# Causal multi-head attention between two half-weighted mixture-of-experts feed-forward passes

A Trainium2 kernel in raw Bass, and a series of changes to it. Each change is traced through the code, then its result is given.

Weight loads are issued and constants prepared in a first block; a second block then runs one software pipeline on the compute engines, with fixed steps at both ends and a loop in between. A step runs attention for batch `b`, the eight experts of feed-forward tile `cur`, and preparation for tile `nxt`. For each expert the tensor engine computes the hidden layer into `b_z`, the scalar engine applies `relu` into `hh` and `hf`, Pool writes the fp16 remainder into `hl`, the tensor engine forms `b_y`, and the vector engine adds it, weighted, to `x`. Side work shares the two PSUM banks `b_ring`, handed out by `s_free` and announced by `s_ring_a` to the scalar engine or `s_ring_d` to the vector engine. Most semaphores are counters: a waiter waits for 1 and then decrements.

## The inputs

The reference program's inputs, by name, type and shape:

~~~text
L0_attn_x: float32 [32, 256, 128]
L0_attn_q_proj: float32 [128, 128]
L0_attn_k_proj: float32 [128, 128]
L0_attn_v_proj: float32 [128, 128]
L0_attn_out_proj: float32 [128, 128]
L0_ffn_gate_W: float32 [128, 8]
L0_ffn_W1: float32 [8, 128, 256]
L0_ffn_b1: float32 [8, 256]
L0_ffn_W2: float32 [8, 256, 128]
L0_ffn_b2: float32 [8, 128]
~~~

## The kernel

This version passes the check below. Parts that the changes do not touch are left out, as marked.

~~~python
import concourse.bass as bass
from concourse import mybir
from contextlib import ExitStack
fp32 = mybir.dt.float32
fp16 = mybir.dt.float16
bf16 = mybir.dt.bfloat16
ALU = mybir.AluOpType
ACT = mybir.ActivationFunctionType
AX = mybir.AxisListType
P = 128
NB, SEQ, D = 32, 256, 128
SB = SEQ // P
NBLK = NB * SB
E, HID = 8, 256
HC = HID // P
TB = 4
TT = TB * P
NT = NBLK // TB
H, HD = 16, 8
NG, NR = 4, 4
SLOT = 3 * HD
EPS = 1e-5
SCALE = 1.0 / float(HD) ** 0.5
WS = 8.0
BIG = -1.0e30
def ds(start, size):
    return bass.ds(start, size)
class Step:
    def __init__(self, b, par, cur, nxt, load, tail=True, here=True, maxima=True, proj=True, settle=False,
                 second=False, first_of_loop=False, opening=0):
        self.b, self.par, self.cur, self.nxt, self.load = b, par, cur, nxt, load
        self.tail, self.here, self.maxima, self.proj, self.settle = tail, here, maxima, proj, settle
        self.second, self.first_of_loop, self.opening = second, first_of_loop, opening
def fixed_steps(i):
    out = []
    for b in (2 * i, 2 * i + 1):
        even = b % 2 == 0
        cur, nxt = (i + 2, i - 1) if even else (i - 1, i + 3)
        out.append(Step(b, b % 2, cur if 0 <= cur < NT else None, nxt if 0 <= nxt < NT else None, not even,
                        tail=1 <= b <= NB, here=0 <= b < NB, maxima=-1 <= b < NB - 1, proj=-2 <= b < NB - 2,
                        settle=b >= NB - 1, second=not even))
    return out
def loop_steps(i):
    return [Step(i * 2, 0, i + 2, i - 1, False, first_of_loop=True),
            Step(i * 2 + 1, 1, i - 1, i + 3, True, second=True)]
def run_all(eng, step):
    none = dict(tail=False, here=False, maxima=False, proj=False)
    step(Step(-4, 0, None, 0, True, opening=1, **none))
    step(Step(-3, 1, 0, 1, True, opening=2, **none))
    for i in range(-1, 1):
        for st in fixed_steps(i):
            step(st)
    with eng.Fori(1, NT - 3) as i:
        for st in loop_steps(i):
            step(st)
    for i in range(NT - 3, NT + 1):
        for st in fixed_steps(i):
            step(st)
def build(nc, x_in, q_proj, k_proj, v_proj, out_proj, gate_w, w1_in, b1_in, w2_in, b2_in, out):
# ... lines 60 to 62 left out
    with ctx:
        def sb(name, shape, dt):
            return ctx.enter_context(nc.sbuf_tensor(name, shape, dt))
        def sem(name):
            return ctx.enter_context(nc.semaphore(name))
# ... lines 68 to 73 left out
        w1 = [sb(f"w1_{k}", [P, E * HID], fp16) for k in ("hi", "lo")]
        w2f = sb("w2f", [P, E * HC * D], fp32)
        w2 = [sb(f"w2_{k}", [P, E * HC * D], fp16) for k in ("hi", "lo")]
        b1r = sb("b1r", [E * HC, P], fp32)
        b1 = sb("b1", [P, E * HC], fp32)
        b2f = sb("b2f", [96, D], fp32)
        b2 = sb("b2", [96, D], fp16)
# ... lines 81 to 85 left out
        SLOTS = {"qh": (0, 1), "ql": (2,), "kh": (0, 2), "kl": (1,)}
# ... lines 87 to 100 left out
        cwT = sb("cwT", [96, TT], fp16)
        hf = [sb(f"hf{i}", [P, HC, TT], fp32) for i in range(2)]
        hh = [sb(f"hh{i}", [P, HC, TT], fp16) for i in range(2)]
        hl = [sb(f"hl{i}", [P, HC, TT], fp16) for i in range(2)]
        spare = sb("spare", [P, 4], fp32)
        a_stats = sb("a_stats", [P, SB, 6], fp32)
# ... lines 107 to 119 left out
        cT = sb("cT", [P, SEQ], fp32)
        rden = sb("rden", [P, SB, NG], fp32)
        cn = sb("cn", [P, SB, D], fp32)
        cnT = sb("cnT", [P, SEQ], fp32)
        ps = [ctx.enter_context(nc.psum_tensor(f"bank{i}", [P, 512], fp32)) for i in range(8)]
        b_z, b_y, b_ring, b_s, b_pv = ps[0:2], ps[2], ps[3:5], ps[5:7], ps[7]
        s_xin = sem("x_loaded")
        s_store = sem("x_final")
        s_out = sem("x_stored")
        s_var = sem("var")
        s_rstd = sem("rstd")
        s_xn = sem("xn")
        s_xTh = sem("xTh")
        s_shift = sem("shift")
        s_exp = sem("exp")
        s_cw = sem("cw")
        s_z = sem("z")
        s_hf = sem("hf")
        s_h = sem("h")
        s_y = sem("y")
        s_acc = sem("acc")
        s_avar = sem("a_var")
        s_arstd = sem("a_rstd")
        s_axn = sem("a_xn")
        s_ring_a = sem("ring_a")
        s_ring_d = sem("ring_d")
        s_free = [sem(f"free{i}") for i in range(2)]
        s_qkh = sem("qkh")
        s_marr = sem("marr")
        s_s = sem("s")
        s_e = sem("e")
        s_p = sem("p")
        s_pv = sem("pv")
        s_cT = sem("cT")
        s_ct = sem("ct")
        s_cn = sem("cn")
# ... lines 156 to 166 left out
        with nc.Block() as block:
            @block.sync
            def _(sp):
                sp.dma_start(x[:, 0:TT].rearrange("p (k d) -> p k d", d=D), xin_v[:, 0:TB, :]).then_inc(s_xin, 16)
                for dst, src in ((b1r, b1_in.rearrange("e (c p) -> (e c) p", p=P)), (gw, gate_w)):
                    sp.dma_start(dst[:], src).then_inc(w_in[2], 16)
                sp.dma_start(w1f[:].rearrange("d (e h) -> d e h", e=E),
                             w1_in.rearrange("e d h -> d e h")).then_inc(w_in[0], 16)
                sp.wait_ge(s_zero, 1)
                for k in range(3):
                    sp.dma_start(b2f[32 * k:32 * k + E, :], b2_in).then_inc(w_in[2], 16)
                sp.dma_start(w2f[:].rearrange("p (n o) -> p n o", o=D),
                             w2_in.rearrange("e (c p) o -> p (e c) o", p=P)).then_inc(w_in[1], 16)
                for dst, src in ((wq, q_proj), (wk, k_proj), (wv, v_proj), (wo, out_proj)):
                    sp.dma_start(dst[:], src).then_inc(w_in[3], 16)
                sp.wait_ge(s_xin, 16)
                sp.wait_ge(w_in[2], 80)
            @block.gpsimd
            def _(pool):
                nc.gpsimd.memset(ident[:], 0.0)
                nc.gpsimd.memset(mask[:], 0.0).then_inc(s_izero, 1)
                nc.gpsimd.memset(neg_half[:], -0.5)
                for e in range(E):
                    nc.gpsimd.memset(order[:, :, e], float(E - e))
                pool.wait_ge(s_izero, 1)
                nc.gpsimd.affine_select(out=ident[:], in_=ident[:], compare_op=ALU.not_equal, fill=1.0, base=0,
                                        pattern=[[-1, P]], channel_multiplier=1).then_inc(s_ident, 1)
                nc.gpsimd.affine_select(out=mask[:], in_=mask[:], compare_op=ALU.is_ge, fill=BIG, base=0,
                                        pattern=[[0, NG], [-1, P]], channel_multiplier=1)
            @block.tensor
            def _(pe):
                pe.wait_ge(s_ident, 1)
                pe.wait_ge(w_in[2], 80)
                nc.tensor.transpose(ps[0][:, 0:E * HC], b1r[:], ident[0:E * HC, 0:E * HC]).then_inc(s_b1, 1)
            @block.scalar
            def _(act):
                act.wait_ge(w_in[0], 16)
                nc.scalar.activation(w1[0][:], w1f[:], ACT.Copy, scale=WS).then_inc(s_wh[0], 1)
            @block.vector
            def _(dve):
                nc.vector.memset(b2f[:], 0.0).then_inc(s_zero, 1)
                nc.vector.memset(cw3[:], 0.0)
                nc.vector.memset(marr[:], 0.0)
                for i in range(2):
                    nc.vector.memset(va[i][:], 0.0)
                for k in sel:
                    last = nc.vector.memset(sel[k][:], 0.0)
                last.then_inc(s_own, 1)
                dve.wait_ge(s_own, 1)
                dve.sem_inc(s_own, -1)
                for i in range(2):
                    nc.vector.memset(va[i][:, :, :, HD:HD + 1], 1.0)
                dve.wait_ge(s_ident, 1)
                nc.vector.reduce_sum(kones[:], ident[:].rearrange("p (i r) -> p i r", r=32)[:, :, SLOT], AX.X)
                nc.vector.tensor_copy(ident_b[:], ident[:])
                nc.vector.tensor_copy(ident_h[:], ident[:]).then_inc(s_dve, 1)
                dve.wait_ge(s_dve, 1)
                dve.sem_inc(s_dve, -1)
                for k, slots in SLOTS.items():
                    for g in range(NG):
                        for s in slots:
                            nc.vector.tensor_copy(sel[k][:, g, :, s, :],
                                                  ident_h[:, 32 * g:32 * g + 32].rearrange("p (i d) -> p i d", d=HD))
                dve.wait_ge(s_b1, 1)
                nc.vector.tensor_scalar(b1[:], ps[0][:, 0:E * HC], WS, None, ALU.mult)
                nc.vector.tensor_scalar(b2[:], b2f[:], WS * WS, None, ALU.mult).then_inc(s_own, 1)
                dve.wait_ge(s_own, 1)
                nc.vector.scalar_tensor_tensor(out=b2[64:96, :], in0=b2f[64:96, :], scalar=WS * WS,
                                               in1=b2[64:96, :], op0=ALU.mult, op1=ALU.subtract)
        with nc.Block() as block:
            @block.sync
            def _(sp):
                with sp.Fori(1, NT) as t:
                    sp.wait_ge(s_xin, t * 16)
                    sp.dma_start(x[:, ds(t * TT, TT)].rearrange("p (k d) -> p k d", d=D),
                                 xin_v[:, ds(t * TB, TB), :]).then_inc(s_xin, 16)
                sp.wait_ge(s_store, 1)
                sp.sem_inc(s_store, -1)
                with sp.Fori(0, NT) as t:
                    sp.wait_ge(s_store, 1)
                    sp.sem_inc(s_store, -1)
                    sp.dma_start(out_v[:, ds(t * TB, TB), :],
                                 x[:, ds(t * TT, TT)].rearrange("p (k d) -> p k d", d=D)).then_inc(s_out, 16)
                sp.wait_ge(s_out, NT * 16)
            @block.tensor
            def _(pe):
                def first_product(par, e):
                    for c in range(HC):
                        pe.wait_ge(s_h, 1)
                        pe.sem_inc(s_h, -1)
                        w = slice(e * HID + c * P, e * HID + (c + 1) * P)
                        nc.tensor.matmul(b_z[c][:, :], w1[0][:, w], xTh[par][:], start=True, stop=False)
                        nc.tensor.matmul(b_z[c][:, :], w1[0][:, w], xTl[par][:], start=False, stop=False)
                        nc.tensor.matmul(b_z[c][:, :], w1[1][:, w], xTh[par][:],
                                         start=False, stop=True).then_inc(s_z, 1)
                def second_product(e, followed, final):
                    if not followed:
                        pe.wait_ge(s_h, HC)
                    pe.wait_ge(s_acc, 1)
                    pe.sem_inc(s_acc, -1)
                    if final:
                        pe.sem_inc(s_store, 1)
                    for j in range(TB):
                        o, t = b_y[:, j * P:(j + 1) * P], slice(j * P, (j + 1) * P)
                        for c in range(HC):
                            w = slice((e * HC + c) * D, (e * HC + c + 1) * D)
                            nc.tensor.matmul(o, hh[e % 2][:, c, t], w2[0][:, w], start=(c == 0), stop=False)
                            nc.tensor.matmul(o, hh[e % 2][:, c, t], w2[1][:, w], start=False, stop=False)
                            last = nc.tensor.matmul(o, hl[e % 2][:, c, t], w2[0][:, w],
                                                    start=False, stop=(c == HC - 1))
                    last.then_inc(s_y, 1)
                def blocks(bank, n=SB):
                    return [b_ring[bank][:, j * P:(j + 1) * P] for j in range(n)]
                def f_tr():
                    pe.wait_ge(s_xn, 1)
# ... lines 282 to 294 left out
                def f_cwT():
# ... lines 296 to 303 left out
                    last.then_inc(s_ring_a, 1)
                def f_bias():
                    pe.wait_ge(s_free[1], 1)
                    pe.sem_inc(s_free[1], -1)
                    for j, o in enumerate(blocks(1, TB)):
                        last = nc.tensor.matmul(o, cwT[:, j * P:(j + 1) * P], b2[:], start=True, stop=True)
                    last.then_inc(s_ring_d, 1)
# ... lines 311 to 325 left out
                def a_stack(u):
                    bank, i, half = 1 - u % 2, u % 2, u // 2
                    pe.wait_ge(s_free[bank], 1)
                    pe.sem_inc(s_free[bank], -1)
                    for g in range(2):
                        o = b_ring[bank][:, g * SEQ:(g + 1) * SEQ]
                        hi, lo = (sel[k][:, 2 * half + g].rearrange("p i s d -> p (i s d)")
                                  for k in (("qh", "ql"), ("kh", "kl"))[i])
                        nc.tensor.matmul(o, hi, qkh[:, i, :], start=True, stop=False)
                        last = nc.tensor.matmul(o, lo, qkl[:, i, :], start=False, stop=True)
                    last.then_inc(s_ring_a, 1)
# ... lines 337 to 342 left out
                def a_max(par, r, part, bank):
                    pe.wait_ge(s_free[bank], 1)
                    pe.sem_inc(s_free[bank], -1)
                    rows = slice(32 * r, 32 * r + 32)
                    o = b_ring[bank]
                    for n, g in enumerate(range(NG) if part == 0 else (2 * part - 2, 2 * part - 1)):
                        if part == 0:
                            nc.tensor.matmul(o[:, n * P:(n + 1) * P], qs[par][rows, g, 0:P], ks[par][rows, g, 0:P],
                                             start=True, stop=False, tile_position=(32 * r, 0),
                                             skip_group_check=True)
                        else:
                            nc.tensor.matmul(o[:, n * SEQ:(n + 1) * SEQ], qs[par][rows, g, P:SEQ],
                                             ks[par][rows, g, :], start=True, stop=False,
                                             tile_position=(32 * r, 0), skip_group_check=True)
                    if part == 0:
                        o, m = o[:, :], mask[:].rearrange("p i k -> p (i k)")
                    else:
                        o, m = o[:, :].rearrange("p (i k) -> p i k", k=SEQ)[:, :, P:SEQ], mask[:, 0:2, :]
                    nc.tensor.matmul(o, ident_b[:], m, start=False, stop=True,
                                     skip_group_check=True).then_inc(s_ring_d, 1)
                def a_m(u):
                    if u == 0:
                        pe.wait_ge(s_marr, 1)
                        pe.sem_inc(s_marr, -1)
                    pe.wait_ge(s_free[u], 1)
                    pe.sem_inc(s_free[u], -1)
                    for g in range(2):
                        for j in range(SB):
                            o = b_ring[u][:, g * SEQ + j * P:g * SEQ + (j + 1) * P]
                            last = nc.tensor.matmul(o, marr[:, j, 2 * u + g].rearrange("p i r -> p (i r)"),
                                                    ident_h[:], start=True, stop=True)
                    last.then_inc(s_ring_d, 1)
                def a_scores(par, r, part):
                    pe.wait_ge(s_p, 1)
                    pe.sem_inc(s_p, -1)
                    rows = slice(32 * r, 32 * r + 32)
                    bank = b_s[(3 * r + part) % 2]
                    for n, g in enumerate(range(NG) if part == 2 else (2 * part, 2 * part + 1)):
                        if part == 2:
                            last = nc.tensor.matmul(bank[:, n * P:(n + 1) * P], ks[par][rows, g, P:SEQ],
                                                    qs[par][rows, g, P:SEQ], start=True, stop=True,
                                                    tile_position=(32 * r, 0))
                        else:
                            last = nc.tensor.matmul(bank[:, n * SEQ:(n + 1) * SEQ], ks[par][rows, g, 0:P],
                                                    qs[par][rows, g, :], start=True, stop=True,
                                                    tile_position=(32 * r, 0))
                    last.then_inc(s_s, 1)
# ... lines 390 to 412 left out
                    pe.sem_inc(s_free[1], -1)
                    for j, o in enumerate(blocks(1)):
                        last = nc.tensor.transpose(o, cn[:, j, :], ident[:])
                    last.then_inc(s_ring_a, 1)
                def a_tail_b():
                    pe.wait_ge(s_free[1], 1)
                    pe.sem_inc(s_free[1], -1)
                    for j, o in enumerate(blocks(1)):
                        last = nc.tensor.matmul(o, cnT[:, j * P:(j + 1) * P], wo[:], start=True, stop=True)
                    last.then_inc(s_ring_d, 1)
                def ahead(st, s):
                    if s == 0 and st.here and st.settle:
                        for k in range(2):
                            pe.wait_ge(s_free[k], 1)
                    if s % 2 == 0 and st.here:
                        a_scores(st.par, s // 2, 0)
                        a_scores(st.par, s // 2, 1)
                def between(st, s):
                    m, other = st.maxima, 1 - st.par
                    if s % 2 == 0 and (st.here if s else st.tail):
                        a_ct()
                    if s == 0:
                        if m:
                            a_max(other, 0, 2, 0)
                    if s == 1:
                        if m:
                            a_max(other, 0, 1, 0)
                        if st.tail:
                            a_tail_b()
                    if s == 2:
                        if m:
                            a_max(other, 1, 2, 0)
                        if st.proj:
                            a_tr()
                    if s == 3:
                        if m:
                            a_max(other, 2, 2, 0)
                        if st.proj:
                            a_qk()
                    if s == 4:
                        if m:
                            a_max(other, 3, 1, 0)
                        if st.nxt is not None:
                            f_logit()
                    if s == 5 and st.cur is not None:
                        f_cwT()
                    if s == 6 and m:
                        a_m(1)
                    if s == 7 and st.proj:
                        a_stack(2)
                        a_stack(3)
                def behind(st, s):
                    par, m, other = st.par, st.maxima, 1 - st.par
                    if s % 2 == 0 and st.here:
                        a_scores(par, s // 2, 2)
                    if s % 2 == 1 and st.here:
                        a_pv(par, s // 2)
                    if s == 3 and st.nxt is not None:
                        f_tr()
                    if s == 0:
                        if m:
                            a_max(other, 0, 0, 0)
                        if st.tail:
                            a_tail_a()
                    if s in (1, 2) and m:
                        a_max(other, s, 0, 0)
                        a_max(other, s, 1, 1)
                    if s == 3 and m:
                        a_max(other, 3, 0, 0)
                    if s == 4 and m:
                        a_max(other, 3, 2, 0)
                    if s == 5:
                        if m:
                            a_m(0)
                        if st.cur is not None:
                            f_bias()
                    if s == 6 and st.proj:
                        a_stack(0)
                        a_stack(1)
                    if s == 7 and st.proj:
                        a_v()
                state = {"second": False}
                def step(st):
                    for s in range(E):
                        ahead(st, s)
                        if st.cur is not None and s < E - 1:
                            first_product(st.par, s + 1)
                        if s == E - 1 and st.opening == 1:
                            pe.wait_ge(s_wl[0], 1)
                        if s == 0 and st.opening == 2:
                            pe.wait_ge(s_wl[1], 1)
                            pe.wait_ge(w_in[3], 64)
                        if st.nxt is not None and s == E - 1:
                            first_product(1 - st.par, 0)
                        between(st, s)
                        if st.cur is not None:
                            second_product(s, s < E - 1 or st.nxt is not None,
                                           s == 0 and (state["second"] or st.first_of_loop))
                            state["second"] = s == E - 1 and st.second
                        behind(st, s)
                run_all(pe, step)
                pe.wait_ge(s_acc, 1)
                pe.sem_inc(s_acc, -1)
                pe.sem_inc(s_store, 1)
            @block.scalar
            def _(act):
                def relu(par, e):
                    for c in range(HC):
                        act.wait_ge(s_z, 1)
                        act.sem_inc(s_z, -1)
                        b = b1[:, e * HC + c:e * HC + c + 1]
                        nc.scalar.activation(hh[par][:, c, :], b_z[c][:, :], ACT.Relu, bias=b)
                        nc.scalar.activation(hf[par][:, c, :], b_z[c][:, :], ACT.Relu, bias=b).then_inc(s_hf, 1)
                def exp(r, part):
                    act.wait_ge(s_s, 1)
                    act.sem_inc(s_s, -1)
                    nc.scalar.activation(pt[r % 2][:, part, :], b_s[(3 * r + part) % 2][:, :], ACT.Exp,
                                         scale=SCALE).then_inc(s_e, 1)
                def contexts():
                    act.wait_ge(s_pv, 1)
                    act.sem_inc(s_pv, -1)
                    nc.scalar.copy(cT[:], b_pv[:, 0:SEQ]).then_inc(s_cT, 1)
                def stack(par, u):
                    act.wait_ge(s_ring_a, 1)
                    act.sem_inc(s_ring_a, -1)
                    bank, half = 1 - u % 2, u // 2
                    if u % 2 == 0:
                        nc.scalar.copy(qs[par][:, 2 * half:2 * half + 2, :].rearrange("p g t -> p (g t)"),
                                       b_ring[bank][:, :]).then_inc(s_free[bank], 1)
                    else:
                        nc.scalar.activation(ks[par][:, 2 * half:2 * half + 2, :].rearrange("p g t -> p (g t)"),
                                             b_ring[bank][:, :], ACT.Identity,
                                             bias=kones[:, 0:1]).then_inc(s_free[bank], 1)
                def step(st):
                    for s in range(E):
                        if s % 2 == 0 and (st.here if s else st.tail):
                            contexts()
                        if s % 2 == 0 and st.here:
                            exp(s // 2, 0)
                        if st.cur is not None and s < E - 1:
                            relu((s + 1) % 2, s + 1)
                        if st.nxt is not None and s == E - 1:
                            relu(0, 0)
                        if s % 2 == 0 and st.here:
                            exp(s // 2, 1)
                        if s == 2 and st.proj:
                            act.wait_ge(s_ring_a, 1)
                            act.sem_inc(s_ring_a, -1)
                            nc.scalar.copy(a_xT[:], b_ring[1][:, 0:SEQ]).then_inc(s_free[1], 1)
                        if s == 3 and st.proj:
                            act.wait_ge(s_ring_a, 1)
                            act.sem_inc(s_ring_a, -1)
                            nc.scalar.copy(qkh[:].rearrange("p a t -> p (a t)"), b_ring[1][:, :]).then_inc(s_qkh, 1)
                        if s == 5 and st.cur is not None:
                            act.wait_ge(s_ring_a, 1)
                            act.sem_inc(s_ring_a, -1)
                            nc.scalar.copy(cwT[:], b_ring[1][0:96, :]).then_inc(s_free[1], 1)
                        if s == 7 and st.proj:
                            stack(st.par, 2)
                            stack(st.par, 3)
                        if s % 2 == 0 and st.here:
                            exp(s // 2, 2)
                        if s == 0 and st.tail:
                            act.wait_ge(s_ring_a, 1)
                            act.sem_inc(s_ring_a, -1)
                            nc.scalar.copy(cnT[:], b_ring[1][:, 0:SEQ]).then_inc(s_free[1], 1)
                        if s == 3 and st.nxt is not None:
                            act.wait_ge(s_ring_a, 1)
                            act.sem_inc(s_ring_a, -1)
                            nc.scalar.copy(xT[:], b_ring[1][:, :])
                            nc.scalar.copy(xTh[1 - st.par][:], b_ring[1][:, :]).then_inc(s_xTh, 1)
                        if s == 3 and st.opening == 1:
                            act.wait_ge(w_in[1], 16)
                            nc.scalar.activation(w2[0][:], w2f[:], ACT.Copy, scale=WS).then_inc(s_wh[1], 1)
                        if s == 4 and st.nxt is not None:
                            act.wait_ge(s_shift, 1)
                            act.sem_inc(s_shift, -1)
# ... lines 590 to 603 left out
            def _(dve):
                def mark():
                    nc.vector.memset(spare[:, 0:1], 0.0).then_inc(s_x, 1)
# ... lines 607 to 611 left out
                def norm_aggr(n, st_, mv_, s):
                    dve.wait_ge(s, 1)
                    dve.sem_inc(s, -1)
                    for j in range(n):
                        last = nc.vector.bn_aggr(mv_[:, j, :], st_[:, j, :])
                    last.then_inc(s, 1)
                def norm_var(mv_, veps_, s, s_out_):
                    dve.wait_ge(s, 1)
                    dve.sem_inc(s, -1)
                    nc.vector.tensor_scalar_add(veps_[:], mv_[:, :, 1], EPS).then_inc(s_out_, 1)
                def norm_apply(base, n, mv_, rstd_, out_, s_in, s):
                    dve.wait_ge(s_in, 1)
                    dve.sem_inc(s_in, -1)
                    for j in range(n):
                        last = nc.vector.tensor_scalar(out_[:, j, :], x[:, ds(base + j * P, P)], mv_[:, j, 0:1],
                                                       rstd_[:, j:j + 1], ALU.subtract, ALU.mult)
                    last.then_inc(s, 1)
                def weigh(t, par, e):
                    dve.wait_ge(s_y, 1)
                    dve.sem_inc(s_y, -1)
                    dve.wait_ge(s_x, 1)
                    dve.sem_inc(s_x, -1)
                    for j in range(TB):
                        xs = x[:, ds(t * TT + j * P, P)]
                        last = nc.vector.scalar_tensor_tensor(out=xs, in0=b_y[:, j * P:(j + 1) * P],
                                                              scalar=cw[par][:, j, e:e + 1], in1=xs,
                                                              op0=ALU.mult, op1=ALU.add)
                    last.then_inc(s_acc, 1)
                    mark()
                S, W = small, wide
                def row(i):
                    return S[:, i, :]
                def over(i):
                    return S[:, i, :].unsqueeze(2).to_broadcast([P, TB, E])
                LG = b_ring[1][:, 0:TB * E].rearrange("p (j e) -> p j e", e=E)
                def gate_max():
                    dve.wait_ge(s_ring_d, 1)
                    dve.sem_inc(s_ring_d, -1)
                    nc.vector.reduce_max(row(0), LG, AX.X).then_inc(s_gate, 1)
                def gate_shift():
                    dve.wait_ge(s_gate, 1)
                    dve.sem_inc(s_gate, -1)
                    nc.vector.tensor_tensor(W[:, 0], LG, over(0), ALU.subtract).then_inc(s_shift, 1)
                    nc.vector.memset(spare[:, 3:4], 0.0).then_inc(s_free[1], 1)
                def gate_sum():
                    dve.wait_ge(s_exp, 1)
                    dve.sem_inc(s_exp, -1)
                    nc.vector.reduce_sum(row(1), W[:, 1], AX.X).then_inc(s_gate, 1)
# ... lines 660 to 700 left out
                def gate_parts(par):
# ... lines 702 to 704 left out
                    nc.vector.tensor_copy(cw3[:, :, 2, 0:E], half[:])
                    nc.vector.tensor_scalar(cw[par][:], half[:], 1.0 / (WS * WS), None,
                                            ALU.mult).then_inc(s_gate, 1)
                def gate_low():
                    dve.wait_ge(s_gate, 1)
                    dve.sem_inc(s_gate, -1)
                    nc.vector.tensor_tensor(cw3[:, :, 1, 0:E], half[:], cw3[:, :, 0, 0:E],
                                            ALU.subtract).then_inc(s_cw, 1)
                def f_init(t):
                    dve.wait_ge(s_x, 1)
                    dve.sem_inc(s_x, -1)
                    xs = x[:, ds(t * TT, TT)]
                    nc.vector.scalar_tensor_tensor(out=xs, in0=xn[:].rearrange("p j d -> p (j d)"), scalar=0.5,
                                                   in1=xs, op0=ALU.mult, op1=ALU.add).then_inc(s_x, 1)
                def f_bias(t):
                    dve.wait_ge(s_ring_d, 1)
                    dve.sem_inc(s_ring_d, -1)
                    dve.wait_ge(s_x, 1)
                    dve.sem_inc(s_x, -1)
                    xs = x[:, ds(t * TT, TT)]
                    nc.vector.scalar_tensor_tensor(out=xs, in0=b_ring[1][:, :], scalar=1.0 / (WS * WS), in1=xs,
                                                   op0=ALU.mult, op1=ALU.add).then_inc(s_free[1], 1)
                    mark()
                def a_max(r, part, bank):
                    dve.wait_ge(s_ring_d, 1)
                    dve.sem_inc(s_ring_d, -1)
                    if part == 0:
                        o = mx[:, 0, NG * r:NG * r + NG]
                        s = b_ring[bank][:, :].rearrange("p (i k) -> p i k", k=P)
                    else:
                        o = mx[:, 1, NG * r + 2 * part - 2:NG * r + 2 * part]
                        s = b_ring[bank][:, :].rearrange("p (i k) -> p i k", k=SEQ)
                    nc.vector.reduce_max(o, s, AX.X).then_inc(s_free[bank], 1)
                def a_marr():
# ... lines 739 to 741 left out
                    for j in range(SB):
                        last = nc.vector.tensor_scalar(marr[:, j, :, :, SLOT],
                                                       mx[:, j, :].rearrange("p (r g) -> p g r", g=NG),
                                                       -1.0, None, ALU.mult)
                    last.then_inc(s_marr, 1)
                def a_m(par, u):
                    dve.wait_ge(s_ring_d, 1)
                    dve.sem_inc(s_ring_d, -1)
                    q = qs[par][:, 2 * u:2 * u + 2, :].rearrange("p g t -> p (g t)")
                    nc.vector.tensor_tensor(q, q, b_ring[u][:, :], ALU.add).then_inc(s_free[u], 1)
                CT = b_pv[:, SEQ:2 * SEQ].rearrange("p (j g c) -> p j g c", j=SB, g=NG)
                def a_inverse():
                    dve.wait_ge(s_ct, 1)
                    dve.sem_inc(s_ct, -1)
                    nc.vector.reciprocal(rden[:], CT[:, :, :, HD]).then_inc(s_div, 1)
# ... lines 757 to 763 left out
                    dve.wait_ge(s_ring_d, 1)
                    dve.sem_inc(s_ring_d, -1)
                    dve.wait_ge(s_x, 1)
                    dve.sem_inc(s_x, -1)
                    xs = x[:, ds(b * SEQ, SEQ)]
                    nc.vector.tensor_tensor(xs, b_ring[1][:, 0:SEQ], xs, ALU.add).then_inc(s_free[1], 1)
                    mark()
                def split_w(n):
                    dve.wait_ge(s_wh[n], 1)
                    w, wf = ((w1, w1f), (w2, w2f))[n]
                    nc.vector.scalar_tensor_tensor(out=w[1][:], in0=wf[:], scalar=WS, in1=w[0][:],
                                                   op0=ALU.mult, op1=ALU.subtract).then_inc(s_wl[n], 1)
                def step(st):
                    m, f = st.maxima, st.nxt is not None
                    new = 1 - st.par
                    def weigh_(s):
                        if st.cur is not None:
                            weigh(st.cur, st.par, s)
                    if st.tail:
                        a_inverse()
                    if m:
                        a_max(0, 2, 0)
                    if st.tail:
                        a_divide(3)
                    weigh_(0)
                    if m:
                        a_max(0, 0, 0)
                    if st.proj:
                        norm_stats((st.b + 2) * SEQ, SB, a_stats, s_anorm)
                        norm_aggr(SB, a_stats, a_mv, s_anorm)
                        norm_var(a_mv, a_veps, s_anorm, s_avar)
                    if m:
                        a_max(0, 1, 0)
                    if st.tail:
                        a_residual(st.b - 1)
# ... lines 799 to 804 left out
                    if f:
# ... lines 806 to 810 left out
                        norm_stats(st.nxt * TT, TB, stats, s_norm)
                    if st.here:
                        a_inverse()
                    if m:
                        a_max(1, 2, 0)
                    if f:
                        norm_aggr(TB, stats, mv, s_norm)
                    if st.here:
                        a_divide(0)
                    if f:
# ... lines 821 to 831 left out
                    if st.proj:
                        dve.wait_ge(s_qkh, 1)
                        dve.sem_inc(s_qkh, -1)
                        nc.vector.tensor_tensor(qkl[:].rearrange("p a t -> p (a t)"), b_ring[1][:, :],
                                                qkh[:].rearrange("p a t -> p (a t)"),
                                                ALU.subtract).then_inc(s_free[1], 1)
                    weigh_(3)
                    if m:
                        a_max(3, 0, 0)
                    if f:
                        dve.wait_ge(s_xTh, 1)
                        dve.sem_inc(s_xTh, -1)
                        nc.vector.tensor_tensor(xTl[new][:], xT[:], xTh[new][:], ALU.subtract).then_inc(s_free[1], 1)
                    if st.here:
                        a_inverse()
                    if m:
                        a_max(3, 1, 0)
                    if st.here:
                        a_divide(1)
                    if f:
# ... lines 852 to 869 left out
                    if m:
                        a_m(new, 0)
                    if f:
                        ranks(3, 4)
                    if st.cur is not None:
                        f_bias(st.cur)
                    if f:
                        largest(4, 4)
                    if st.here:
                        a_inverse()
                    if m:
                        a_m(new, 1)
                    if st.here:
                        a_divide(2)
                    weigh_(6)
# ... lines 885 to 892 left out
                        gate_total()
                        gate_keep()
                        gate_half()
                        gate_parts(new)
                        gate_low()
                    weigh_(7)
                    if f:
                        f_init(st.nxt)
                for s in s_free + [s_acc, s_cn, s_x]:
                    dve.sem_inc(s, 1)
                run_all(dve, step)
            @block.gpsimd
            def _(pool):
                def rsqrt(s_in, out_, in_, n, s):
                    pool.wait_ge(s_in, 1)
                    pool.sem_inc(s_in, -1)
                    nc.gpsimd.tensor_tensor(out_[:], in_[:], neg_half[:, 0:n], ALU.pow).then_inc(s, 1)
                def split_h(par):
                    for c in range(HC):
                        pool.wait_ge(s_hf, 1)
                        pool.sem_inc(s_hf, -1)
                        nc.gpsimd.tensor_tensor(hl[par][:, c, :], hf[par][:, c, :], hh[par][:, c, :],
                                                ALU.subtract).then_inc(s_h, 1)
                def causal(r, part):
                    pool.wait_ge(s_e, 1)
                    pool.sem_inc(s_e, -1)
                    n, w = (4, P) if part == 2 else (2, SEQ)
                    v = pt[r % 2][:, part, :].rearrange("p (i q) -> p i q", q=w)[:, :, 0:P]
                    nc.gpsimd.affine_select(out=v, in_=v, compare_op=ALU.is_ge, fill=0.0, base=0,
                                            pattern=[[0, n], [1, P]], channel_multiplier=-1).then_inc(s_p, 1)
                def step(st):
                    for s in range(E):
                        if s % 2 == 0 and st.here:
                            causal(s // 2, 0)
                        if st.cur is not None and s < E - 1:
                            split_h((s + 1) % 2)
                        if st.nxt is not None and s == E - 1:
                            split_h(0)
                        if s == 2 and st.nxt is not None:
                            rsqrt(s_var, rstd, veps, TB, s_rstd)
                        if s % 2 == 0 and st.here:
                            causal(s // 2, 1)
                            causal(s // 2, 2)
                        if s == 0 and st.proj:
                            rsqrt(s_avar, a_rstd, a_veps, SB, s_arstd)
                pool.sem_inc(s_h, HC)
                pool.sem_inc(s_p, 2)
                run_all(pool, step)
_INS = ['L0_attn_x', 'L0_attn_q_proj', 'L0_attn_k_proj', 'L0_attn_v_proj', 'L0_attn_out_proj', 'L0_ffn_gate_W',
        'L0_ffn_W1', 'L0_ffn_b1', 'L0_ffn_W2', 'L0_ffn_b2']
_OUTS = [((32, 256, 128), 'float32')]
def kernel(**inputs):
    import numpy as _np
    import concourse.bacc as _bacc
    from concourse import mybir as _mybir
    from concourse.bass_utils import run_bass_kernel_spmd as _run
    nc = _bacc.Bacc("TRN2", target_bir_lowering=False, num_devices=1)
    arrays, args = {}, []
    for name in _INS:
        a = _np.ascontiguousarray(inputs[name])
        arrays[f"in_{name}_dram"] = a
        args.append(nc.dram_tensor(f"in_{name}_dram", a.shape, _mybir.dt.from_np(a.dtype), kind="ExternalInput").ap())
    for i, (shape, dtype) in enumerate(_OUTS):
        dt = _mybir.dt.from_np(_np.dtype(dtype))
        args.append(nc.dram_tensor(f"out_{i}_dram", shape, dt, kind="ExternalOutput").ap())
# ... lines 958 to 961 left out
~~~

## The check

Each version is built for the chip and then run in the instruction-level simulator with its race detector on. The run must end, and the outputs must be finite and agree with the reference within bounds. A version can fail by a data race (a PSUM bank conflict among them), a semaphore race, a deadlock, NaN or inf, wrong values, a read of memory that it has not written, or a refusal by the build. The simulator fills memory that was never written with NaN and refuses most reads of bytes that still belong to an earlier tile.

## Change 1, to the kernel above

~~~diff
--- before.py
+++ after.py
@@ -30,6 +30,7 @@
                  second=False, first_of_loop=False, opening=0):
         self.b, self.par, self.cur, self.nxt, self.load = b, par, cur, nxt, load
         self.tail, self.here, self.maxima, self.proj, self.settle = tail, here, maxima, proj, settle
+        self.alone = not (here or maxima)
         self.second, self.first_of_loop, self.opening = second, first_of_loop, opening
 def fixed_steps(i):
     out = []
@@ -134,8 +135,8 @@
         s_exp = sem("exp")
         s_cw = sem("cw")
         s_z = sem("z")
-        s_hf = sem("hf")
-        s_h = sem("h")
+        s_hf = [sem(f"hf{c}") for c in range(HC)]
+        s_h = [sem(f"h{c}") for c in range(HC)]
         s_y = sem("y")
         s_acc = sem("acc")
         s_avar = sem("a_var")
@@ -252,8 +253,8 @@
             def _(pe):
                 def first_product(par, e):
                     for c in range(HC):
-                        pe.wait_ge(s_h, 1)
-                        pe.sem_inc(s_h, -1)
+                        pe.wait_ge(s_h[c], 1)
+                        pe.sem_inc(s_h[c], -1)
                         w = slice(e * HID + c * P, e * HID + (c + 1) * P)
                         nc.tensor.matmul(b_z[c][:, :], w1[0][:, w], xTh[par][:], start=True, stop=False)
                         nc.tensor.matmul(b_z[c][:, :], w1[0][:, w], xTl[par][:], start=False, stop=False)
@@ -261,7 +262,8 @@
                                          start=False, stop=True).then_inc(s_z, 1)
                 def second_product(e, followed, final):
                     if not followed:
-                        pe.wait_ge(s_h, HC)
+                        for c in range(HC):
+                            pe.wait_ge(s_h[c], 1)
                     pe.wait_ge(s_acc, 1)
                     pe.sem_inc(s_acc, -1)
                     if final:
@@ -427,6 +429,8 @@
                     if s % 2 == 0 and st.here:
                         a_scores(st.par, s // 2, 0)
                         a_scores(st.par, s // 2, 1)
+                    if s == 6 and st.cur is not None:
+                        f_bias()
                 def between(st, s):
                     m, other = st.maxima, 1 - st.par
                     if s % 2 == 0 and (st.here if s else st.tail):
@@ -481,11 +485,8 @@
                         a_max(other, 3, 0, 0)
                     if s == 4 and m:
                         a_max(other, 3, 2, 0)
-                    if s == 5:
-                        if m:
-                            a_m(0)
-                        if st.cur is not None:
-                            f_bias()
+                    if s == 5 and m:
+                        a_m(0)
                     if s == 6 and st.proj:
                         a_stack(0)
                         a_stack(1)
@@ -522,7 +523,7 @@
                         act.sem_inc(s_z, -1)
                         b = b1[:, e * HC + c:e * HC + c + 1]
                         nc.scalar.activation(hh[par][:, c, :], b_z[c][:, :], ACT.Relu, bias=b)
-                        nc.scalar.activation(hf[par][:, c, :], b_z[c][:, :], ACT.Relu, bias=b).then_inc(s_hf, 1)
+                        nc.scalar.activation(hf[par][:, c, :], b_z[c][:, :], ACT.Relu, bias=b).then_inc(s_hf[c], 1)
                 def exp(r, part):
                     act.wait_ge(s_s, 1)
                     act.sem_inc(s_s, -1)
@@ -626,6 +627,11 @@
                         last = nc.vector.tensor_scalar(out_[:, j, :], x[:, ds(base + j * P, P)], mv_[:, j, 0:1],
                                                        rstd_[:, j:j + 1], ALU.subtract, ALU.mult)
                     last.then_inc(s, 1)
+                def split_h(par):
+                    dve.wait_ge(s_hf[1], 1)
+                    dve.sem_inc(s_hf[1], -1)
+                    nc.vector.tensor_tensor(hl[par][:, 1, :], hf[par][:, 1, :], hh[par][:, 1, :],
+                                            ALU.subtract).then_inc(s_h[1], 1)
                 def weigh(t, par, e):
                     dve.wait_ge(s_y, 1)
                     dve.sem_inc(s_y, -1)
@@ -778,6 +784,8 @@
                     new = 1 - st.par
                     def weigh_(s):
                         if st.cur is not None:
+                            if st.alone and s < E - 1:
+                                split_h((s + 1) % 2)
                             weigh(st.cur, st.par, s)
                     if st.tail:
                         a_inverse()
@@ -907,12 +915,12 @@
                     pool.wait_ge(s_in, 1)
                     pool.sem_inc(s_in, -1)
                     nc.gpsimd.tensor_tensor(out_[:], in_[:], neg_half[:, 0:n], ALU.pow).then_inc(s, 1)
-                def split_h(par):
-                    for c in range(HC):
-                        pool.wait_ge(s_hf, 1)
-                        pool.sem_inc(s_hf, -1)
+                def split_h(par, halves):
+                    for c in halves:
+                        pool.wait_ge(s_hf[c], 1)
+                        pool.sem_inc(s_hf[c], -1)
                         nc.gpsimd.tensor_tensor(hl[par][:, c, :], hf[par][:, c, :], hh[par][:, c, :],
-                                                ALU.subtract).then_inc(s_h, 1)
+                                                ALU.subtract).then_inc(s_h[c], 1)
                 def causal(r, part):
                     pool.wait_ge(s_e, 1)
                     pool.sem_inc(s_e, -1)
@@ -925,9 +933,9 @@
                         if s % 2 == 0 and st.here:
                             causal(s // 2, 0)
                         if st.cur is not None and s < E - 1:
-                            split_h((s + 1) % 2)
+                            split_h((s + 1) % 2, (0,) if st.alone else (0, 1))
                         if st.nxt is not None and s == E - 1:
-                            split_h(0)
+                            split_h(0, (0, 1))
                         if s == 2 and st.nxt is not None:
                             rsqrt(s_var, rstd, veps, TB, s_rstd)
                         if s % 2 == 0 and st.here:
@@ -935,7 +943,8 @@
                             causal(s // 2, 2)
                         if s == 0 and st.proj:
                             rsqrt(s_avar, a_rstd, a_veps, SB, s_arstd)
-                pool.sem_inc(s_h, HC)
+                for c in range(HC):
+                    pool.sem_inc(s_h[c], 1)
                 pool.sem_inc(s_p, 2)
                 run_all(pool, step)
 _INS = ['L0_attn_x', 'L0_attn_q_proj', 'L0_attn_k_proj', 'L0_attn_v_proj', 'L0_attn_out_proj', 'L0_ffn_gate_W',
~~~

The change gives `s_hf` and `s_h` one semaphore per half, has the vector engine split half 1 in steps where `st.alone` holds, and moves the tensor engine's `f_bias` to `ahead` at `s == 6`. Two things are to be checked: whether each count of `s_hf[1]` reaches the engine it is meant for, and whether `f_bias` and `a_m(1)` still fill `b_ring[1]` in the order the vector engine drains it.

`relu` increments `s_hf[1]` for every expert, and two engines decrement it. Pool takes expert 0 of each tile through `split_h(0, (0, 1))`; the vector engine takes experts 1 to 7 in alone steps. In the step with `b` = -4, `nxt` is 0, so at `s == 7` `relu(0, 0)` raises `s_hf[1]` from 0 to 1 for Pool. The step with `b` = -3 has `cur` = 0 and neither `tail` nor `maxima`, so the vector engine's first wait there is `dve.wait_ge(s_hf[1], 1)`, meant for expert 1.

Pool's split signals only `s_h`, and the tensor engine waits on that. From there the way to the vector engine runs through `first_product(1, 1)`, `s_z`, `relu` and `s_hf[1]` itself. Nothing orders the vector engine's wait after Pool's decrement: expert 0's count can satisfy it before `hf[1]` half 1 is written, or Pool can remove that count first.

`s_ring_d` still announces `a_m(0)` on `b_ring[0]`, then `f_bias` and `a_m(1)` on `b_ring[1]`, the order the vector engine drains. The bank holds; the wait on `s_hf[1]` is a semaphore race.

Verdict: it fails with a semaphore race.

Result: the version failed with a semaphore race.

~~~text
SemaphoreRace: DVE (I-7448) waits for semaphore $112 hf1 >= 1 but is not ordered after Pool (I-10237) (decremented it to 0), which can make it false again after Activation (I-5875) (incremented it to 1) met it: on hardware the wait may pass before that, after it, or never.
~~~

## Change 2, to the kernel above

~~~diff
--- before.py
+++ after.py
@@ -30,6 +30,7 @@
                  second=False, first_of_loop=False, opening=0):
         self.b, self.par, self.cur, self.nxt, self.load = b, par, cur, nxt, load
         self.tail, self.here, self.maxima, self.proj, self.settle = tail, here, maxima, proj, settle
+        self.alone = not (here or maxima)
         self.second, self.first_of_loop, self.opening = second, first_of_loop, opening
 def fixed_steps(i):
     out = []
@@ -134,8 +135,9 @@
         s_exp = sem("exp")
         s_cw = sem("cw")
         s_z = sem("z")
-        s_hf = sem("hf")
-        s_h = sem("h")
+        s_hf = [sem(f"hf{c}") for c in range(HC)]
+        s_hfd = sem("hfd")
+        s_h = [sem(f"h{c}") for c in range(HC)]
         s_y = sem("y")
         s_acc = sem("acc")
         s_avar = sem("a_var")
@@ -252,8 +254,8 @@
             def _(pe):
                 def first_product(par, e):
                     for c in range(HC):
-                        pe.wait_ge(s_h, 1)
-                        pe.sem_inc(s_h, -1)
+                        pe.wait_ge(s_h[c], 1)
+                        pe.sem_inc(s_h[c], -1)
                         w = slice(e * HID + c * P, e * HID + (c + 1) * P)
                         nc.tensor.matmul(b_z[c][:, :], w1[0][:, w], xTh[par][:], start=True, stop=False)
                         nc.tensor.matmul(b_z[c][:, :], w1[0][:, w], xTl[par][:], start=False, stop=False)
@@ -261,7 +263,8 @@
                                          start=False, stop=True).then_inc(s_z, 1)
                 def second_product(e, followed, final):
                     if not followed:
-                        pe.wait_ge(s_h, HC)
+                        for c in range(HC):
+                            pe.wait_ge(s_h[c], 1)
                     pe.wait_ge(s_acc, 1)
                     pe.sem_inc(s_acc, -1)
                     if final:
@@ -516,13 +519,13 @@
                 pe.sem_inc(s_store, 1)
             @block.scalar
             def _(act):
-                def relu(par, e):
+                def relu(par, e, done):
                     for c in range(HC):
                         act.wait_ge(s_z, 1)
                         act.sem_inc(s_z, -1)
                         b = b1[:, e * HC + c:e * HC + c + 1]
                         nc.scalar.activation(hh[par][:, c, :], b_z[c][:, :], ACT.Relu, bias=b)
-                        nc.scalar.activation(hf[par][:, c, :], b_z[c][:, :], ACT.Relu, bias=b).then_inc(s_hf, 1)
+                        nc.scalar.activation(hf[par][:, c, :], b_z[c][:, :], ACT.Relu, bias=b).then_inc(done[c], 1)
                 def exp(r, part):
                     act.wait_ge(s_s, 1)
                     act.sem_inc(s_s, -1)
@@ -550,9 +553,9 @@
                         if s % 2 == 0 and st.here:
                             exp(s // 2, 0)
                         if st.cur is not None and s < E - 1:
-                            relu((s + 1) % 2, s + 1)
+                            relu((s + 1) % 2, s + 1, (s_hf[0], s_hfd) if st.alone else s_hf)
                         if st.nxt is not None and s == E - 1:
-                            relu(0, 0)
+                            relu(0, 0, s_hf)
                         if s % 2 == 0 and st.here:
                             exp(s // 2, 1)
                         if s == 2 and st.proj:
@@ -626,6 +629,11 @@
                         last = nc.vector.tensor_scalar(out_[:, j, :], x[:, ds(base + j * P, P)], mv_[:, j, 0:1],
                                                        rstd_[:, j:j + 1], ALU.subtract, ALU.mult)
                     last.then_inc(s, 1)
+                def split_h(par):
+                    dve.wait_ge(s_hfd, 1)
+                    dve.sem_inc(s_hfd, -1)
+                    nc.vector.tensor_tensor(hl[par][:, 1, :], hf[par][:, 1, :], hh[par][:, 1, :],
+                                            ALU.subtract).then_inc(s_h[1], 1)
                 def weigh(t, par, e):
                     dve.wait_ge(s_y, 1)
                     dve.sem_inc(s_y, -1)
@@ -778,6 +786,8 @@
                     new = 1 - st.par
                     def weigh_(s):
                         if st.cur is not None:
+                            if st.alone and s < E - 1:
+                                split_h((s + 1) % 2)
                             weigh(st.cur, st.par, s)
                     if st.tail:
                         a_inverse()
@@ -907,12 +917,12 @@
                     pool.wait_ge(s_in, 1)
                     pool.sem_inc(s_in, -1)
                     nc.gpsimd.tensor_tensor(out_[:], in_[:], neg_half[:, 0:n], ALU.pow).then_inc(s, 1)
-                def split_h(par):
-                    for c in range(HC):
-                        pool.wait_ge(s_hf, 1)
-                        pool.sem_inc(s_hf, -1)
+                def split_h(par, halves):
+                    for c in halves:
+                        pool.wait_ge(s_hf[c], 1)
+                        pool.sem_inc(s_hf[c], -1)
                         nc.gpsimd.tensor_tensor(hl[par][:, c, :], hf[par][:, c, :], hh[par][:, c, :],
-                                                ALU.subtract).then_inc(s_h, 1)
+                                                ALU.subtract).then_inc(s_h[c], 1)
                 def causal(r, part):
                     pool.wait_ge(s_e, 1)
                     pool.sem_inc(s_e, -1)
@@ -925,9 +935,9 @@
                         if s % 2 == 0 and st.here:
                             causal(s // 2, 0)
                         if st.cur is not None and s < E - 1:
-                            split_h((s + 1) % 2)
+                            split_h((s + 1) % 2, (0,) if st.alone else (0, 1))
                         if st.nxt is not None and s == E - 1:
-                            split_h(0)
+                            split_h(0, (0, 1))
                         if s == 2 and st.nxt is not None:
                             rsqrt(s_var, rstd, veps, TB, s_rstd)
                         if s % 2 == 0 and st.here:
@@ -935,7 +945,8 @@
                             causal(s // 2, 2)
                         if s == 0 and st.proj:
                             rsqrt(s_avar, a_rstd, a_veps, SB, s_arstd)
-                pool.sem_inc(s_h, HC)
+                for c in range(HC):
+                    pool.sem_inc(s_h[c], 1)
                 pool.sem_inc(s_p, 2)
                 run_all(pool, step)
 _INS = ['L0_attn_x', 'L0_attn_q_proj', 'L0_attn_k_proj', 'L0_attn_v_proj', 'L0_attn_out_proj', 'L0_ffn_gate_W',
~~~

The change splits `s_hf` and `s_h` by half, adds `s_hfd`, and hands half 1 of `hl` to the vector engine in steps where `st.alone` holds. Two things are to be checked: whether increments of `s_h[1]` from two engines reach `first_product` in expert order, and whether `relu` signals `s_hfd` exactly for the experts on which the vector engine's `split_h` waits.

Pool seeds `s_h[1]` with 1, and `first_product` for expert 0 of the first tile takes it. From then on `first_product` must take the count before it issues the half-1 matmuls; their `s_z` releases `relu`, and `relu` releases the split that adds the next count. So `s_h[1]` never exceeds 1, and each increment follows the previous take. At the change from Pool's expert 0 to the vector engine's expert 1, the take by `first_product(par, 1)` lies between. From expert 7 back to Pool's next expert 0, that tile's first product lies between. With `nxt` None, `second_product` only waits and leaves the count for it.

Steps with `st.alone` and a `cur` have `b` = -3, -2 and 33. In each, `relu` is passed `(s_hf[0], s_hfd)` for experts 1 to 7, seven counts, and `weigh_` calls `split_h((s + 1) % 2)` for `s < E - 1`, seven waits on the same buffers. Expert 0 uses `relu(0, 0, s_hf)` and Pool's `(0, 1)`. Thus `s_hfd` has one consumer and `s_hf[1]` only Pool. `first_product` for `s + 1` precedes `second_product` for `s`, so splitting before `weigh` waits on nothing later.

Verdict: it passes the check.

Result: the version passed the check.

## Change 3, on top of change 2

~~~diff
--- before.py
+++ after.py
@@ -430,6 +430,8 @@
                     if s % 2 == 0 and st.here:
                         a_scores(st.par, s // 2, 0)
                         a_scores(st.par, s // 2, 1)
+                    if s == 6 and st.cur is not None:
+                        f_bias()
                 def between(st, s):
                     m, other = st.maxima, 1 - st.par
                     if s % 2 == 0 and (st.here if s else st.tail):
@@ -484,11 +486,8 @@
                         a_max(other, 3, 0, 0)
                     if s == 4 and m:
                         a_max(other, 3, 2, 0)
-                    if s == 5:
-                        if m:
-                            a_m(0)
-                        if st.cur is not None:
-                            f_bias()
+                    if s == 5 and m:
+                        a_m(0)
                     if s == 6 and st.proj:
                         a_stack(0)
                         a_stack(1)
@@ -630,8 +629,8 @@
                                                        rstd_[:, j:j + 1], ALU.subtract, ALU.mult)
                     last.then_inc(s, 1)
                 def split_h(par):
-                    dve.wait_ge(s_hfd, 1)
-                    dve.sem_inc(s_hfd, -1)
+                    dve.wait_ge(s_hf[1], 1)
+                    dve.sem_inc(s_hf[1], -1)
                     nc.vector.tensor_tensor(hl[par][:, 1, :], hf[par][:, 1, :], hh[par][:, 1, :],
                                             ALU.subtract).then_inc(s_h[1], 1)
                 def weigh(t, par, e):
~~~

The change moves the tensor engine's `f_bias` from `behind` at `s == 5` to `ahead` at `s == 6`, and makes the vector engine's `split_h` wait on and decrement `s_hf[1]` instead of `s_hfd`. Two things are to be checked: whether `s_ring_d` still announces `f_bias` between `a_m(0)` and `a_m(1)`, and whether `relu` signals the semaphore that `split_h` consumes for the same half.

On the tensor queue `a_m(0)` stays in `behind` at `s == 5`, `f_bias` follows in `ahead` at `s == 6`, and `a_m(1)` comes in `between` at `s == 6`. The vector engine drains `a_m(new, 0)`, `f_bias(st.cur)`, `a_m(new, 1)`. `s_ring_d` keeps its order.

In the step with `b` = -3, `st.alone` holds, so `relu` signals `s_hf[0]` and `s_hfd` for experts 1 to 7. `split_h` now waits on `s_hf[1]`, whose only earlier count came from `relu(0, 0, s_hf)` in the step before and belongs to Pool's `split_h(0, (0, 1))`. No line orders the two takers, a second fault, but one count cannot serve both.

With Pool as taker, the vector engine stops at expert 1 with `s_hf[1]` at 0. `first_product(1, 1)` has used the last `s_h[1]`, so the tensor engine stops in expert 2 at `c` = 1. The scalar engine then waits on `s_z` for expert 2's half 1, and Pool on `s_hf[0]` for expert 3. The next `s_hf[1]` comes from `relu(0, 0, s_hf)` at `s == 7`, behind that `s_z` wait. The circle is closed: a deadlock.

Verdict: it deadlocks.

Result: the version deadlocked.

~~~text
DeadlockException: Deadlock detected!
simulate(): machine quiescent with 5 timeline(s) still parked — deadlock:
  Core 0: PE waits for PL, PL waits for ACT, ACT waits for PE.
  The program has branches, so an instruction said to be still to come may never run.
  Core 0: PE is stuck at I-284 (EventSemaphore, just before kernel.py:260): h1 (Sem115) is 0 and must be >= 1. PL I-10268 (TensorTensor, kernel.py:923) would add 1, but comes 15 instructions after I-10246, where PL is stuck; 78 more instructions would add to it.
  Core 0: PL is stuck at I-10246 (EventSemaphore, just before kernel.py:923): hf0 (Sem111) is 0 and must be >= 1. ACT I-5895 (Activation, kernel.py:527) would add 1, but comes 5 instructions after I-5889, where ACT is stuck; 76 more instructions would add to it.
[cut]
~~~

## Change 4, on top of change 2

~~~diff
--- before.py
+++ after.py
@@ -430,6 +430,8 @@
                     if s % 2 == 0 and st.here:
                         a_scores(st.par, s // 2, 0)
                         a_scores(st.par, s // 2, 1)
+                    if s == 6 and st.cur is not None:
+                        f_bias()
                 def between(st, s):
                     m, other = st.maxima, 1 - st.par
                     if s % 2 == 0 and (st.here if s else st.tail):
@@ -484,11 +486,8 @@
                         a_max(other, 3, 0, 0)
                     if s == 4 and m:
                         a_max(other, 3, 2, 0)
-                    if s == 5:
-                        if m:
-                            a_m(0)
-                        if st.cur is not None:
-                            f_bias()
+                    if s == 5 and m:
+                        a_m(0)
                     if s == 6 and st.proj:
                         a_stack(0)
                         a_stack(1)
~~~

The change moves the tensor engine's `f_bias` call from `behind` at `s == 5` to `ahead` at `s == 6`, leaving the division of `split_h` between two engines alone. Two things are to be checked: whether no wait now ahead of `f_bias` depends on vector work queued after its own `f_bias`, and whether `s_ring_d` and `s_free[1]` still pair `f_bias` and `a_m(1)` with their consumers.

In alone steps `here` and `maxima` are false, so `f_bias` ends `behind` at 5 or is all of `ahead` at 6: the same instruction stream. In every other step with a `cur`, `here` holds and two calls move in front of `f_bias`: `a_scores(st.par, 3, 0)` and `a_scores(st.par, 3, 1)`. `s_p` starts at 2 and gains one per `causal`, so these tenth and eleventh takes use `causal(2, 1)` and `causal(2, 2)`. Those need `exp(2, 1)` and `exp(2, 2)`, which the scalar engine runs at `s == 4`, ahead of the `cwT` copy that `f_bias` already awaited. Their scores were issued by `ahead` and `behind` at `s == 4`. None of this depends on vector work after `f_bias(st.cur)`.

The `cwT` copy adds one to `s_free[1]` and the tensor `f_bias` takes it; the vector `f_bias` adds one and `a_m(1)` takes it. The two `a_scores` read `ks` and `qs` and otherwise touch only `b_s`, `s_p` and `s_s`. `s_ring_d` is raised by `a_m(0)`, `f_bias`, `a_m(1)`, and matmuls complete in program order (the Trainium skill, "PSUM — Partial Sum Buffer"), so each count meets its own consumer.

Verdict: it passes the check.

Result: the version passed the check.
